# A change to a kernel

A Trainium2 kernel in Tile for eight cores. Each change is traced through the code before it is run; then its result is given, and at the end why.

## The inputs

From the reference program:

~~~python
kernel_name = 'mk_prb_d1_jaxref_r4_2a484f'
_drawn_inputs = setup_float32
def setup_float32(seed: int=0):
    np.random.seed(seed)
    _w = jnp.asarray
    def _L0_attn_setup():
        import jax, jax.numpy as jnp
        import numpy as np
        N_HEADS = 16
        D_MODEL = 256
        SEQ_LEN = 512
        BATCH = 4
        key = jax.random.key(0)
        k1, k2, k3 = jax.random.split(key, 3)
        std = 1.0 / np.sqrt(D_MODEL)
        x = jax.random.normal(k1, (BATCH, SEQ_LEN, D_MODEL), dtype=jnp.float32)
        w_qkv = std * jax.random.normal(k2, (D_MODEL, 3 * D_MODEL), dtype=jnp.float32)
        w_o = std * jax.random.normal(k3, (D_MODEL, D_MODEL), dtype=jnp.float32)
        return {'x': x, 'w_qkv': w_qkv, 'w_o': w_o}
    _L0_attn_in = _L0_attn_setup()
    def _L0_ffn_setup():
        import jax, jax.numpy as jnp
        import numpy as np
        B, T, C, E, K, CAP, H = (8, 512, 256, 8, 2, 1024, 1024)
        key = jax.random.key(0)
        ks = jax.random.split(key, 6)
        s = 0.02
        return {'x': jax.random.normal(ks[0], (B, T, C), jnp.float32), 'rw1': s * jax.random.normal(ks[1], (C, H), jnp.float32), 'rb1': jnp.zeros((H,), jnp.float32), 'rw2': s * jax.random.normal(ks[2], (H, E), jnp.float32), 'rb2': jnp.zeros((E,), jnp.float32), 'ew1': s * jax.random.normal(ks[3], (E, C, H), jnp.float32), 'eb1': jnp.zeros((E, H), jnp.float32), 'ew2': s * jax.random.normal(ks[4], (E, H, C), jnp.float32), 'eb2': jnp.zeros((E, C), jnp.float32)}
    _L0_ffn_in = _L0_ffn_setup()
    _d = {'L0_attn_x': _L0_attn_in['x'], 'L0_attn_w_qkv': _L0_attn_in['w_qkv'], 'L0_attn_w_o': _L0_attn_in['w_o'], 'L0_ffn_rw1': _L0_ffn_in['rw1'], 'L0_ffn_rb1': _L0_ffn_in['rb1'], 'L0_ffn_rw2': _L0_ffn_in['rw2'], 'L0_ffn_rb2': _L0_ffn_in['rb2'], 'L0_ffn_ew1': _L0_ffn_in['ew1'], 'L0_ffn_eb1': _L0_ffn_in['eb1'], 'L0_ffn_ew2': _L0_ffn_in['ew2'], 'L0_ffn_eb2': _L0_ffn_in['eb2']}
    _x0 = _d['L0_attn_x']
    _d['L0_attn_x'] = jax.random.normal(jax.random.fold_in(jax.random.key(0), 1), (8, 1024, 256), dtype=_x0.dtype)
    del _x0
    return _d
def setup_float32(seed=0):
    import zlib
    import numpy as np
    out = dict(_drawn_inputs(seed))
    spreads = {'L0_ffn_rb1': (0.0, 0.1),
     'L0_ffn_rb2': (0.0, 0.1),
     'L0_ffn_eb1': (0.0, 0.423),
     'L0_ffn_eb2': (0.0, 0.1)}
    factors = {}
    for name, (base, spread) in spreads.items():
        noise = np.random.default_rng([zlib.crc32(name.encode()), seed]).standard_normal(out[name].shape)
        drawn = base * np.exp(spread * noise) if base else spread * noise
        out[name] = jnp.asarray(drawn.astype(out[name].dtype))
    for name, factor in factors.items():
        out[name] = (out[name] * factor).astype(out[name].dtype)
    return out
def setup_inputs():
    return {k: jnp.asarray(v).astype(jnp.bfloat16) for k, v in setup_float32(0).items()}
~~~

## The kernel

This version passes the check below.

~~~python
import contextlib
import concourse.bass as bass
import concourse.tile as tile
from concourse import mybir
from concourse.masks import make_identity
from concourse.libnrt import PhysicalAddress
from concourse.replica_groups import get_dma_mask_from_physical, logical_to_physical_core_id
F32 = mybir.dt.float32
BF = mybir.dt.bfloat16
I32 = mybir.dt.int32
U32 = mybir.dt.uint32
ALU = mybir.AluOpType
ACTF = mybir.ActivationFunctionType
AX = mybir.AxisListType
GROUPS = [list(range(8))]
def input_shard_spec():
    ax = ("core_a", "core_b", "hbm")
    return {
        "L0_attn_x": (ax, None, None),
        "L0_ffn_ew1": (ax, None, None),
        "L0_ffn_eb1": (ax, None),
        "L0_ffn_ew2": (ax, None, None),
        "L0_ffn_eb2": (ax, None),
    }
def kernel(tc, ins, outs):
    nc = tc.nc
    out = outs[0]
    x = ins["L0_attn_x"]
    wqkv = ins["L0_attn_w_qkv"]
    wo = ins["L0_attn_w_o"]
    rw1, rb1, rw2, rb2 = (ins["L0_ffn_" + k] for k in ("rw1", "rb1", "rw2", "rb2"))
    ew1, eb1, ew2, eb2 = (ins["L0_ffn_" + k] for k in ("ew1", "eb1", "ew2", "eb2"))
    with contextlib.ExitStack() as st:
        cp = st.enter_context(tc.tile_pool(name="cp", bufs=1))
        wk = st.enter_context(tc.tile_pool(name="wk", bufs=2))
        ptp = st.enter_context(tc.tile_pool(name="ptp", bufs=6))
        dp = st.enter_context(tc.tile_pool(name="dp", bufs=1, space=bass.MemoryType.DRAM))
        ps_r = st.enter_context(tc.psum_pool(name="ps_r", bufs=7))
        ps_o = st.enter_context(tc.psum_pool(name="ps_o", bufs=1))
        st.enter_context(tc.manual_schedule(engines={mybir.EngineType.PE}))
        def bank(shape, dtype=F32):
            return ps_r.tile(shape, dtype, name="bk", tag="r")
        def heat(t, n):
            for _ in range(n):
                nc.tensor.matmul(t[:], lhsT=ones[:], rhs=ones512[:], start=True, stop=True)
        nc.scalar.preload_act_table_set("natural_log_exp_and_others")
        x8 = cp.tile([128, 8, 256], BF, name="x8")
        xsrc = x[:, :, :].rearrange("o (t p) c -> p (o t) c", p=128)
        nc.sync.dma_start(out=x8[:, 0:4, :], in_=xsrc[:, 0:4, :])
        nc.scalar.dma_start(out=x8[:, 4:8, :], in_=xsrc[:, 4:8, :])
        wqkv_s = cp.tile([128, 2, 768], BF, name="wqkv_s")
        nc.sync.dma_start(out=wqkv_s[:], in_=wqkv[:, :].rearrange("(c p) n -> p c n", p=128))
        rw1_s = cp.tile([128, 2, 1024], BF, name="rw1_s")
        nc.sync.dma_start(out=rw1_s[:], in_=rw1[:, :].rearrange("(c p) n -> p c n", p=128))
        rb1_b = cp.tile([128, 8], BF, name="rb1_b")
        nc.sync.dma_start(out=rb1_b[:], in_=rb1[:].rearrange("(p k) -> p k", k=8))
        rw2_s = cp.tile([128, 8, 8], BF, name="rw2_s")
        nc.sync.dma_start(out=rw2_s[:], in_=rw2[:, :].rearrange("(p k) e -> p k e", k=8))
        rb2_b = cp.tile([128, 8], BF, name="rb2_b")
        nc.sync.dma_start(out=rb2_b[:], in_=rb2[:].rearrange("(o e) -> o e", o=1).to_broadcast([128, 8]))
        eb1_b = cp.tile([128, 8], BF, name="eb1_b")
        nc.sync.dma_start(out=eb1_b[:], in_=eb1[:, :].rearrange("o (p k) -> p (o k)", k=8))
        eb2_b = cp.tile([128, 256], BF, name="eb2_b")
        nc.sync.dma_start(out=eb2_b[:], in_=eb2[:, :].to_broadcast([128, 256]))
        ew1_s = cp.tile([128, 2, 1024], BF, name="ew1_s")
        nc.sync.dma_start(out=ew1_s[:], in_=ew1[:, :, :].rearrange("o (c p) n -> p (o c) n", p=128))
        ew2_s = cp.tile([128, 8, 256], BF, name="ew2_s")
        nc.sync.dma_start(out=ew2_s[:], in_=ew2[:, :, :].rearrange("o (p k) c -> p (o k) c", k=8))
        wo_s = cp.tile([128, 2, 256], BF, name="wo_s")
        nc.sync.dma_start(out=wo_s[:], in_=wo[:, :].rearrange("(c p) n -> p c n", p=128))
        pid = nc.partition_id()
        eps = cp.tile([128, 1], F32, name="eps")
        nc.vector.memset(eps[:], 1e-5)
        ident = cp.tile([128, 128], BF, name="ident")
        make_identity(nc, ident[:])
        V = cp.tile([128, 8, 16, 17], BF, name="V")
        nc.vector.memset(V[:, :, :, 16:17], 1.0)
        ones512 = cp.tile([128, 512], BF, name="ones512")
        nc.vector.memset(ones512[:], 1.0)
        ones = ones512[:, 0:128]
        mk65 = cp.tile([128, 65], BF, name="mk65")
        nc.vector.memset(mk65[:], 0.0)
        rmask = cp.tile([128, 8, 64], F32, name="rmask")
        nc.vector.memset(rmask[:], 1.0)
        nc.vector.memset(rmask[:, :, 0:1], 0.0)
        own = cp.tile([128, 1], F32, name="own")
        nc.vector.tensor_copy(out=own[:], in_=rmask[:, bass.ds(pid, 1), 0])
        eb1_f = cp.tile([128, 8], F32, name="eb1_f")
        tri_le = cp.tile([128, 128], BF, name="tri_le")
        nc.gpsimd.affine_select(out=tri_le[:], in_=ones[:], pattern=[[1, 128]], base=0, channel_multiplier=-1,
                                compare_op=ALU.is_ge, fill=0.0)
        tri_gt = cp.tile([128, 128], BF, name="tri_gt")
        nc.gpsimd.affine_select(out=tri_gt[:], in_=ones[:], pattern=[[-1, 128]], base=-1, channel_multiplier=1,
                                compare_op=ALU.is_ge, fill=0.0)
        umat = cp.tile([128, 128], BF, name="umat")
        nc.gpsimd.memset(umat[:], -1.0)
        nc.gpsimd.affine_select(out=umat[:], in_=umat[:], pattern=[[-1, 128]], base=0, channel_multiplier=1,
                                compare_op=ALU.is_ge, fill=0.0)
        emap = cp.tile([128, 8, 8], F32, name="emap")
        nc.gpsimd.iota(emap[:], pattern=[[0, 8], [-1, 8]], base=8, channel_multiplier=0, allow_small_or_imprecise_dtypes=True)
        eoff = cp.tile([128, 8, 8], F32, name="eoff")
        nc.gpsimd.iota(eoff[:], pattern=[[1024, 8], [0, 8]], base=0, channel_multiplier=0, allow_small_or_imprecise_dtypes=True)
        iota_s = cp.tile([64, 1024], F32, name="iota_s")
        nc.gpsimd.iota(iota_s[:], pattern=[[1, 1024]], base=0, channel_multiplier=0, allow_small_or_imprecise_dtypes=True)
        scol = cp.tile([128, 8], F32, name="scol")
        nc.gpsimd.iota(scol[:], pattern=[[128, 8]], base=0, channel_multiplier=1, allow_small_or_imprecise_dtypes=True)
        gi = cp.tile([64, 1], I32, name="gi")
        nc.gpsimd.iota(gi[:], pattern=[[0, 1]], base=0, channel_multiplier=1)
        gm = cp.tile([64, 1], I32, name="gm")
        nc.vector.tensor_single_scalar(out=gm[:], in_=gi[:], scalar=7, op=ALU.bitwise_and)
        rt = cp.tile([64, 2], BF, name="rt")
        nc.vector.tensor_scalar(out=rt[:, 0:1], in0=gm[:], scalar1=0.0, scalar2=None, op0=ALU.is_equal)
        nc.vector.tensor_scalar(out=rt[:, 1:2], in0=rt[:, 0:1], scalar1=-8.0, scalar2=1.0, op0=ALU.mult, op1=ALU.add)
        nc.vector.memset(rt[0:1, :], 0.0)
        w4 = wqkv_s[:].rearrange("p c (h k) -> p c h k", k=48)
        wq_s = cp.tile([128, 2, 16, 32], BF, name="wq_s")
        nc.gpsimd.tensor_copy(out=wq_s[:], in_=w4[:, :, :, 0:32])
        wk_s = cp.tile([128, 2, 16, 32], BF, name="wk_s")
        wk_copy = nc.gpsimd.tensor_copy(out=wk_s[:], in_=w4[:, :, :, 16:48])
        def evac(on_act, o, i):
            if on_act:
                nc.scalar.copy(out=o, in_=i)
            else:
                nc.vector.tensor_copy(out=o, in_=i)
        xn = cp.tile([128, 8, 256], BF, name="xn")
        xnT = cp.tile([128, 2, 1024], BF, name="xnT")
        mvs, rss = {}, {}
        def ln_stats(h):
            stats = wk.tile([128, 4, 6], F32, name="stats")
            mvs[h] = wk.tile([128, 4, 2], F32, name="mv")
            for t in range(4):
                nc.vector.bn_stats(out=stats[:, t, :], in_=x8[:, 4 * h + t, :])
            for t in range(4):
                nc.vector.bn_aggr(out=mvs[h][:, t, :], in_=stats[:, t, :])
        def ln_rstd(h):
            rss[h] = wk.tile([128, 4], F32, name="rs")
            nc.scalar.activation(out=rss[h][:], in_=mvs[h][:, :, 1], func=ACTF.Ln, bias=eps[:])
            nc.scalar.activation(out=rss[h][:], in_=rss[h][:], func=ACTF.Exp, scale=-0.5)
        def ln_apply(h):
            for t in range(4):
                nc.vector.tensor_scalar(out=xn[:, 4 * h + t, :], in0=x8[:, 4 * h + t, :], scalar1=mvs[h][:, t, 0:1],
                                        scalar2=rss[h][:, t:t + 1], op0=ALU.subtract, op1=ALU.mult)
        def xn_transpose(h):
            pts = [bank([128, 512], BF) for _ in range(2)]
            for c in range(2):
                for t in range(4):
                    nc.tensor.transpose(pts[c][:, t * 128:(t + 1) * 128], xn[:, 4 * h + t, c * 128:(c + 1) * 128], ident[:])
            return pts
        def xn_evac(h, pts):
            for c in range(2):
                evac(c == 0, xnT[:, c, 512 * h:512 * h + 512], pts[c][:])
        warm = bank([128, 512])
        heat(warm, 12)
        with tc.manual_schedule(engines={mybir.EngineType.DVE, mybir.EngineType.Activation}):
            ln_stats(0)
            ln_rstd(0)
            ln_apply(0)
            pts0 = xn_transpose(0)
            ln_stats(1)
            xn_evac(0, pts0)
            ln_rstd(1)
            ln_apply(1)
        xn_all = dp.tile([8192, 256], BF, name="xn_all")
        with tc.collective(replica_groups=GROUPS, shared_outs=[xn_all[:]], sems=1, stream="x") as cc:
            (recv,) = cc.sems
            inc = cc.remote_dma_broadcast_einops(xn_all[:].rearrange("(r p c) f -> p r (c f)", r=8, p=128),
                                                 xn[:].rearrange("p c f -> p (c f)"), remote_sem=recv,
                                                 repeat="R p f -> S p R f")
            cc.wait_inc(recv, inc, acquire=[xn_all[:]])
        QK = [cp.tile([128, 1024], BF, name=f"QK{g}") for g in range(4)]
        KV = [cp.tile([128, 1024], BF, name=f"KV{g}") for g in range(4)]
        def proj(g, hh, which, on_act=False):
            dst, w = ((QK, wq_s), (KV, wk_s))[which]
            pp = bank([128, 512])
            for c in range(2):
                nc.tensor.matmul(pp[:], lhsT=w[:, c, 4 * g:4 * g + 4, :].rearrange("p h k -> p (h k)"),
                                 rhs=xnT[:, c, 512 * hh:512 * hh + 512], start=c == 0, stop=c == 1)
            evac(on_act, dst[g][:, 512 * hh:512 * hh + 512], pp[:])
            if hh:
                for a in range(4):
                    nc.sync.dma_start(out=KV[g][32 * a:32 * a + 16, 512:1024], in_=QK[g][32 * a + 16:32 * a + 32, 512:1024])
        def vproj(t2, on_act=False):
            pv_ = bank([128, 2, 256])
            for i in range(2):
                t = 2 * t2 + i
                for c in range(2):
                    nc.tensor.matmul(pv_[:, i, :], lhsT=xnT[:, c, t * 128:(t + 1) * 128],
                                     rhs=w4[:, c, :, 32:48], start=c == 0, stop=c == 1)
            evac(on_act, V[:, 2 * t2:2 * t2 + 2, :, 0:16], pv_[:].rearrange("p t (h d) -> p t h d", d=16))
        big = cp.tile([128, 16384], BF, name="big")
        rhT = big[:, 0:8192].rearrange("p (k n) -> p k n", k=8)
        hT = big[:, 8192:16384].rearrange("p (k n) -> p k n", k=8)
        allfin = big[:].rearrange("p (t r c) -> p t r c", t=4, r=8)
        def ffn1(w, b, src, dst, hh, k, on_act=False):
            w_v = w[:].rearrange("p c (m k) -> p c k m", k=8)
            pp = bank([128, 512])
            for c in range(2):
                nc.tensor.matmul(pp[:], lhsT=w_v[:, c, k, :], rhs=src[:, c, 512 * hh:512 * hh + 512],
                                 start=c == 0, stop=c == 1)
            if on_act:
                return nc.scalar.activation(out=dst[:, k, 512 * hh:512 * hh + 512], in_=pp[:], func=ACTF.Relu, bias=eb1_f[:, k:k + 1])
            return nc.vector.tensor_scalar(out=dst[:, k, 512 * hh:512 * hh + 512], in0=pp[:], scalar1=b[:, k:k + 1],
                                           scalar2=0.0, op0=ALU.add, op1=ALU.max)
        L = cp.tile([128, 8, 8], F32, name="L")
        def logits(t):
            pl = bank([128, 512])
            heat(pl, 1 if t > 3 else 0)
            pl = pl[:, 0:8]
            for k in range(8):
                nc.tensor.matmul(pl, lhsT=rhT[:, k, t * 128:(t + 1) * 128], rhs=rw2_s[:, k, :], start=k == 0, stop=k == 7)
            nc.vector.tensor_tensor(out=L[:, t, :], in0=pl, in1=rb2_b[:], op=ALU.add)
        oh = cp.tile([128, 2, 8, 8], F32, name="oh")
        mine = cp.tile([128, 8, 8], BF, name="mine")
        every = cp.tile([128, 8, 64], BF, name="every")
        ev = every[:].rearrange("p r (e t) -> p e r t", e=8)
        pg = cp.tile([128, 2, 8], F32, name="pg")
        def route():
            def pick(src, i):
                m = cp.tile([128, 8], F32, name=f"m{i}")
                nc.vector.tensor_reduce(out=m[:], in_=src[:], axis=AX.X, op=ALU.max)
                k = cp.tile([128, 8, 8], F32, name=f"k{i}")
                nc.vector.tensor_tensor(out=k[:], in0=src[:], in1=m[:].unsqueeze(2).to_broadcast([128, 8, 8]), op=ALU.is_equal)
                nc.vector.tensor_tensor(out=k[:], in0=k[:], in1=emap[:], op=ALU.mult)
                km = cp.tile([128, 8], F32, name=f"km{i}")
                nc.vector.tensor_reduce(out=km[:], in_=k[:], axis=AX.X, op=ALU.max)
                nc.vector.tensor_tensor(out=oh[:, i], in0=k[:], in1=km[:].unsqueeze(2).to_broadcast([128, 8, 8]), op=ALU.is_equal)
                return m
            m1 = pick(L, 0)
            L2 = cp.tile([128, 8, 8], F32, name="L2")
            nc.vector.scalar_tensor_tensor(out=L2[:], in0=oh[:, 0], scalar=-1e30, in1=L[:], op0=ALU.mult, op1=ALU.add)
            m2 = pick(L2, 1)
            T["routed"] = nc.vector.tensor_tensor(out=mine[:].rearrange("p e t -> p t e"), in0=oh[:, 0], in1=oh[:, 1], op=ALU.add)
            with tc.collective(replica_groups=GROUPS, shared_outs=[every[:]], sems=1) as cc:
                (recv,) = cc.sems
                inc = cc.remote_dma_broadcast_einops(every[:], mine[:].rearrange("p e t -> p (e t)"), remote_sem=recv,
                                                     repeat="R p f -> S p R f")
                cc.wait_inc(recv, inc, acquire=[every[:]])
            ew = cp.tile([128, 8], F32, name="ew")
            nc.vector.tensor_tensor(out=ew[:], in0=m2[:], in1=m1[:], op=ALU.subtract)
            nc.scalar.activation(out=ew[:], in_=ew[:], func=ACTF.Exp)
            nc.vector.tensor_scalar(out=pg[:, 0, :], in0=ew[:], scalar1=1.0, scalar2=None, op0=ALU.add)
            nc.vector.reciprocal(out=pg[:, 0, :], in_=pg[:, 0, :])
            nc.vector.tensor_tensor(out=pg[:, 1, :], in0=pg[:, 0, :], in1=ew[:], op=ALU.mult)
        def expert_slots():
            nc.vector.tensor_copy(out=mk65[:, 1:65].rearrange("p (r t) -> p r t", t=8),
                                  in_=ev[:, bass.ds(pid, 1), :, :].rearrange("p o r t -> p (o r) t"))
            ex = cp.tile([128, 64], BF, name="ex")
            nc.vector.tensor_tensor_scan(out=ex[:], data0=ones[:, 0:64], data1=mk65[:, 0:64], initial=0.0,
                                         op0=ALU.mult, op1=ALU.add)
            pc = bank([128, 512])
            heat(pc, 2)
            pc = pc[0:64, 0:130]
            nc.tensor.matmul(pc[:, 0:128], lhsT=mk65[:, 1:65], rhs=tri_le[:], start=True, stop=False)
            nc.tensor.matmul(pc[:, 0:128], lhsT=mk65[:, 0:64], rhs=tri_gt[:], start=False, stop=True)
            nc.tensor.matmul(pc[:, 128:129], lhsT=ex[:], rhs=ones[:, 0:1], start=True, stop=True)
            tp = cp.tile([64, 1], F32, name="tp")
            nc.vector.tensor_copy(out=tp[:], in_=pc[:, 128:129])
            dC = cp.tile([64, 128], BF, name="dC")
            nc.vector.tensor_copy(out=dC[:], in_=pc[:, 0:128])
            S = cp.tile([64, 1024], BF, name="S")
            for h in range(2):
                step_s = nc.vector.tensor_scalar(out=S[:, 512 * h:512 * h + 512], in0=iota_s[:, 512 * h:512 * h + 512], scalar1=tp[:],
                                        scalar2=None, op0=ALU.is_ge)
            with tc.issue_after(step_s.ins):
                guard_max(0)
            yield 3
            pr = bank([128, 8, 2])
            for hi in range(8):
                nc.tensor.matmul(pr[:, hi, :], lhsT=S[:, hi * 128:hi * 128 + 128], rhs=rt[:], start=True, stop=True)
            cnt = cp.tile([128, 8], F32, name="cnt")
            rowb = cp.tile([128, 8], F32, name="rowb")
            nc.vector.tensor_copy(out=rowb[:], in_=pr[:, :, 1])
            nc.vector.scalar_tensor_tensor(out=rowb[:], in0=pr[:, :, 0], scalar=1024.0, in1=rowb[:], op0=ALU.mult, op1=ALU.add)
            idx = [cp.tile([128, 4], U32, name=f"idx{h}") for h in range(2)]
            for h in range(2):
                pgc = bank([128, 4, 128])
                for i in range(4):
                    hi = 4 * h + i
                    nc.tensor.matmul(pgc[:, i, :], lhsT=S[:, hi * 128:hi * 128 + 128], rhs=dC[:], start=True, stop=True)
                for i in range(4):
                    hi = 4 * h + i
                    junk = wk.tile([128, 128], BF, name="junk")
                    nc.vector.tensor_scalar(out=junk[:], in0=pgc[:, i, :], scalar1=scol[:, hi:hi + 1], scalar2=0.0,
                                            op0=ALU.is_le, op1=ALU.add, accum_out=cnt[:, hi:hi + 1])
                hs = slice(4 * h, 4 * h + 4)
                idf = wk.tile([128, 4], F32, name="idf")
                nc.vector.scalar_tensor_tensor(out=idf[:], in0=cnt[:, hs], scalar=8.0, in1=rowb[:, hs], op0=ALU.mult, op1=ALU.add)
                T["idx_ins"] = nc.vector.tensor_scalar(out=idx[h][:], in0=idf[:], scalar1=8191.0, scalar2=None, op0=ALU.min)
                for i in range(4):
                    nc.gpsimd.indirect_dma_start(out=xg[:, 4 * h + i, :], out_offset=None, in_=xn_all[:],
                                                 in_offset=bass.IndirectOffsetOnAxis(ap=idx[h][:, i:i + 1], axis=0))
                yield 1.5
        def owner_slots():
            pa = bank([128, 512])
            nc.tensor.matmul(pa[:], lhsT=ones[:], rhs=ev, start=True, stop=True)
            pb = bank([128, 8, 8])
            nc.tensor.matmul(pb[:].rearrange("p e t -> p (e t)"), lhsT=umat[:], rhs=mine[:].rearrange("p e t -> p (e t)"),
                             start=True, stop=True)
            incl = cp.tile([128, 8, 64], F32, name="incl")
            nc.vector.tensor_tensor_scan(out=incl[:].rearrange("p e t -> p (e t)"), data0=rmask[:].rearrange("p e t -> p (e t)"),
                                         data1=pa[:], initial=0.0, op0=ALU.mult, op1=ALU.add)
            posO = cp.tile([128, 8, 8], F32, name="posO")
            nc.vector.tensor_tensor(out=posO[:], in0=incl[:, :, bass.ds(pid * 8, 8)], in1=pb[:], op=ALU.add)
            keep = cp.tile([128, 8, 8], F32, name="keep")
            nc.vector.tensor_scalar(out=keep[:], in0=posO[:], scalar1=1024.0, scalar2=None, op0=ALU.is_lt)
            pq = cp.tile([128, 8, 8], F32, name="pq")
            nc.vector.tensor_scalar(out=pq[:], in0=posO[:], scalar1=1023.0, scalar2=None, op0=ALU.min)
            nc.vector.tensor_tensor(out=pq[:], in0=pq[:], in1=eoff[:], op=ALU.add)
            tmp = cp.tile([128, 2, 8, 8], F32, name="tmp")
            nc.vector.tensor_tensor(out=tmp[:], in0=oh[:], in1=pq[:].rearrange("p e t -> p t e").unsqueeze(1).to_broadcast([128, 2, 8, 8]), op=ALU.mult)
            s = cp.tile([128, 2, 8], F32, name="s")
            nc.vector.tensor_reduce(out=s[:], in_=tmp[:], axis=AX.X, op=ALU.add)
            tmp2 = cp.tile([128, 2, 8, 8], F32, name="tmp2")
            nc.vector.tensor_tensor(out=tmp2[:], in0=oh[:], in1=keep[:].rearrange("p e t -> p t e").unsqueeze(1).to_broadcast([128, 2, 8, 8]), op=ALU.mult)
            w = cp.tile([128, 2, 8], F32, name="w")
            nc.vector.tensor_reduce(out=w[:], in_=tmp2[:], axis=AX.X, op=ALU.add)
            nc.vector.tensor_tensor(out=w[:], in0=w[:], in1=pg[:], op=ALU.mult)
            si = cp.tile([128, 2, 8], I32, name="si")
            nc.vector.tensor_copy(out=si[:], in_=s[:])
            parts = []
            for i, (sh1, op1, msk, op2) in enumerate((
                    (0x300, ALU.bitwise_and, 3, ALU.logical_shift_left),
                    (0x1C00, ALU.bitwise_and, 2, ALU.arith_shift_right),
                    (0x7F, ALU.bitwise_and, 1, ALU.logical_shift_left),
                    (7, ALU.arith_shift_right, 1, ALU.bitwise_and))):
                q = cp.tile([128, 2, 8], I32, name=f"q{i}")
                nc.vector.tensor_scalar(out=q[:], in0=si[:], scalar1=sh1, scalar2=msk, op0=op1, op1=op2)
                parts.append(q)
            rows = cp.tile([128, 2, 8], I32, name="rows")
            nc.vector.tensor_tensor(out=parts[0][:], in0=parts[0][:], in1=parts[1][:], op=ALU.bitwise_or)
            nc.vector.tensor_tensor(out=parts[2][:], in0=parts[2][:], in1=parts[3][:], op=ALU.bitwise_or)
            T["rows_ins"] = nc.vector.tensor_tensor(out=rows[:], in0=parts[0][:], in1=parts[2][:], op=ALU.bitwise_or)
            T["rows"], T["w"] = rows, w
        def weight_diag(t):
            for k in range(2):
                gs.tensor_scalar(out=dg[:, k, t, :], in0=ident[:], scalar1=T["w"][:, k, t:t + 1], scalar2=1.0, op0=ALU.mult, op1=ALU.mult)
        eo = cp.tile([128, 8, 256], BF, name="eo")
        eo_all = dp.tile([8192, 256], BF, name="eo_all")
        eo_v = eo_all[:].rearrange("(q r p c) f -> q p r (c f)", q=4, r=8, p=128)
        xg = cp.tile([128, 8, 256], BF, name="xg")
        xgT = cp.tile([128, 2, 1024], BF, name="xgT")
        gk = cp.tile([128, 8, 2, 256], BF, name="gk")
        dg = cp.tile([128, 2, 8, 128], BF, name="dg")
        fin = cp.tile([128, 8, 256], BF, name="fin")
        atq = cp.tile([128, 8, 256], BF, name="atq")
        ov = out[:, :, :].rearrange("b (t p) c -> p t b c", p=128)
        T = {}
        def xg_transpose(hh):
            for c in range(2):
                pt = bank([128, 512], BF)
                for t in range(4):
                    nc.tensor.transpose(pt[:, t * 128:(t + 1) * 128], xg[:, 4 * hh + t, c * 128:(c + 1) * 128], ident[:])
                nc.vector.tensor_copy(out=xgT[:, c, 512 * hh:512 * hh + 512], in_=pt[:])
        def ffn2(c2, cc):
            pe2 = bank([128, 2, 256])
            for i in range(2):
                c = 2 * c2 + i
                if i:
                    yield 1.5
                for k in range(8):
                    nc.tensor.matmul(pe2[:, i, :], lhsT=hT[:, k, c * 128:(c + 1) * 128], rhs=ew2_s[:, k, :],
                                     start=k == 0, stop=k == 7)
            nc.vector.tensor_tensor(out=eo[:, 2 * c2:2 * c2 + 2, :], in0=pe2[:],
                                    in1=eb2_b[:].unsqueeze(1).to_broadcast([128, 2, 256]), op=ALU.add)
            T["eo_inc"] = cc.remote_dma_broadcast_einops(eo_v[c2], eo[:, 2 * c2:2 * c2 + 2, :].rearrange("p c f -> p (c f)"),
                                                         remote_sem=cc.sems[c2], repeat="R p f -> S p R f")
            yield 1.5
        PIECES = [(0, 2), (2, 2), (4, 2), (6, 1), (7, 1)]
        def combine_moe(n):
            t0, nt = PIECES[n]
            pw = bank([128, nt, 256])
            for i in range(nt):
                for k in range(2):
                    nc.tensor.matmul(pw[:, i, :], lhsT=dg[:, k, t0 + i, :], rhs=gk[:, t0 + i, k, :],
                                     start=i == 0 and k == 0, stop=False)
            return pw
        def combine(n, cc, pw=None):
            t0, nt = PIECES[n]
            if t0 < 7:
                merge(t0, t0 + nt, 0, 256)
            atT = wk.tile([128, 2, nt * 128], BF, name="atT")
            pt = bank([128, 2, nt * 128], BF)
            for i in range(nt):
                for c in range(2):
                    nc.tensor.transpose(pt[:, c, i * 128:(i + 1) * 128], atq[:, t0 + i, c * 128:(c + 1) * 128], ident[:])
            nc.vector.tensor_copy(out=atT[:], in_=pt[:])
            pw = pw or combine_moe(n)
            for i in range(nt):
                for c in range(2):
                    nc.tensor.matmul(pw[:, i, :], lhsT=atT[:, c, i * 128:i * 128 + 128], rhs=wo_s[:, c, :],
                                     start=False, stop=i == nt - 1 and c == 1)
            nc.vector.tensor_tensor(out=fin[:, t0:t0 + nt, :], in0=pw[:], in1=x8[:, t0:t0 + nt, :], op=ALU.add)
            slot = allfin[:, t0 // 2, :, 256 * (t0 % 2):256 * (t0 % 2) + 256 * nt]
            for arm in tc.SwitchCoreId([mybir.EngineType.Pool]):
                rank = arm.logical % 8
                base = arm.logical - rank
                phys = [logical_to_physical_core_id(base + r, arm.node_id_4) for r in range(8)]
                masks = [get_dma_mask_from_physical(phys[r], phys[0]) for r in range(8)]
                if rank == 0:
                    if n == 0:
                        cc.wait_entry_barrier(synchronizes=[big[:]])
                    cc.wait_inc(cc.sems[n], sum(bin(m_).count("1") for m_ in masks[1:]), acquire=[slot])
                else:
                    pa = PhysicalAddress.from_phys(phys[0], node_id=arm.node_id_4)
                    cc.remote_dma(slot[:, rank], fin[:, t0:t0 + nt, :].rearrange("p t c -> p (t c)"),
                                  remote_sem=cc.sems[n], pid=pa.pnc, routing_id=pa.rid, dma_engine_mask=masks[rank])
            for t in range(t0, t0 + nt):
                nc.sync.dma_start(out=ov[:, t, 0], in_=fin[:, t, :])
                nc.sync.dma_start(out=ov[:, t, 1:8], in_=slot[:, 1:8, (t - t0) * 256:(t - t0) * 256 + 256])
        with tc.issue_after(wk_copy.ins):
            nc.gpsimd.tensor_copy(out=eb1_f[:], in_=eb1_b[:])
        slow = cp.tile([128, 8, 256], BF, name="slow")
        nc.gpsimd.memset(slow[:], 0.0)
        unsafe = cp.tile([128, 1], I32, name="unsafe")
        gs = nc.gpsimd
        def tree(buf, op):
            n = buf.shape[-1]
            while n > 1:
                n //= 2
                lo, hi = buf[..., 0:n], buf[..., n:2 * n]
                if op == ALU.max:
                    gs.tensor_tensor(out=hi, in0=hi, in1=lo, op=ALU.subtract)
                    gs.tensor_scalar(out=hi, in0=hi, scalar1=0.0, scalar2=None, op0=ALU.max)
                    gs.tensor_tensor(out=lo, in0=lo, in1=hi, op=ALU.add)
                else:
                    gs.tensor_tensor(out=lo, in0=lo, in1=hi, op=op)
        am = cp.tile([128, 4], F32, name="am")
        def guard_max(g):
            nc.vector.tensor_reduce(out=am[:, g:g + 1], in_=QK[g][:], axis=AX.X, op=ALU.max, apply_absolute_value=True)
        def guard():
            row = cp.tile([1, 4, 2, 16, 4], F32, name="row")
            nc.sync.dma_start(out=row[:].rearrange("o a w d g -> o (a w d) g"), in_=am[:])
            cst = cp.tile([128, 2], F32, name="cst")
            for i, v in enumerate((-1.0, 2.718281828459045)):
                gs.memset(cst[:, i:i + 1], v)
            pr_ = cp.tile([1, 4, 4, 16], F32, name="pr_")
            for a in range(4):
                gs.tensor_tensor(out=pr_[:, a].rearrange("o g d -> o d g"), in0=row[:, a, 0], in1=row[:, a, 1], op=ALU.mult)
            tree(pr_[:], ALU.add)
            hm = cp.tile([1, 16], F32, name="hm")
            gs.tensor_scalar(out=hm[:], in0=pr_[:, :, :, 0].rearrange("o a g -> o (a g)"), scalar1=1280.0, scalar2=None, op0=ALU.is_le)
            tree(hm[:], ALU.mult)
            flag = cp.tile([1, 1], I32, name="flag")
            gs.tensor_scalar(out=flag[:], in0=hm[:, 0:1], scalar1=-1.0, scalar2=1.0, op0=ALU.mult, op1=ALU.add)
            flag_d = dp.tile([1, 1], I32, name="flag_d")
            nc.sync.dma_start(out=flag_d[:], in_=flag[:])
            nc.sync.dma_start(out=unsafe[:], in_=flag_d[:].to_broadcast([128, 1]))
            qk_d = dp.tile([4, 128, 1024], BF, name="qk_d")
            v_d = dp.tile([16, 1024, 16], BF, name="v_d")
            s_ = cp.tile([128, 1024], F32, name="s_")
            mt = cp.tile([128, 1024], F32, name="mt")
            s0 = cp.tile([128, 1], F32, name="s0")
            kb = cp.tile([128, 2048], BF, name="kb")
            qt = cp.tile([128, 16], BF, name="qt")
            pd = cp.tile([128, 2048], F32, name="pd")
            pe = cp.tile([128, 16, 128], F32, name="pe")
            pkd = pd[:].rearrange("p (k d) -> p k d", d=16)
            pdk = pd[:].rearrange("p (d k) -> p d k", d=16)
            with tc.If(gs.value_load(flag[0:1, 0:1], min_val=0, max_val=1)):
                for g in range(4):
                    gs.dma_start(out=qk_d[g], in_=QK[g][:])
                for h in range(16):
                    gs.dma_start(out=v_d[h].rearrange("(t p) d -> p t d", p=128), in_=V[:, :, h, 0:16])
                for t in range(8):
                    n = 128 * t + 128
                    for h in range(16):
                        g, a = divmod(h, 4)
                        with nc.allow_non_contiguous_dma("head dimension of 128 tokens"):
                            gs.dma_start(out=qt[:], in_=qk_d[g, 32 * a:32 * a + 16, t * 128:t * 128 + 128].rearrange("d p -> p d"))
                        for j in range(t + 1):
                            gs.dma_start(out=kb[:].rearrange("p (d k) -> p d k", d=16),
                                         in_=qk_d[g, 32 * a + 16:32 * a + 32, j * 128:j * 128 + 128].unsqueeze(0).to_broadcast([128, 16, 128]))
                            gs.tensor_tensor(out=pkd, in0=kb[:].rearrange("p (d k) -> p k d", d=16),
                                             in1=qt[:].unsqueeze(1).to_broadcast([128, 128, 16]), op=ALU.mult)
                            tree(pkd, ALU.add)
                            gs.tensor_copy(out=s_[:, j * 128:j * 128 + 128], in_=pkd[:, :, 0])
                        gs.tensor_copy(out=s0[:], in_=s_[:, 0:1])
                        gs.tensor_scalar(out=s_[:, 0:n], in0=s_[:, 0:n], scalar1=s0[:], scalar2=None, op0=ALU.subtract)
                        if n < 1024:
                            gs.memset(s_[:, n:], 0.0)
                        last = s_[:, n - 128:n]
                        gs.affine_select(out=last, in_=last, pattern=[[-1, 128]], base=0, channel_multiplier=1,
                                         compare_op=ALU.is_ge, fill=0.0)
                        gs.tensor_copy(out=mt[:], in_=s_[:])
                        tree(mt[:], ALU.max)
                        gs.tensor_scalar(out=s_[:], in0=s_[:], scalar1=mt[:, 0:1], scalar2=None, op0=ALU.subtract)
                        gs.tensor_scalar(out=s_[:], in0=s_[:], scalar1=1.0 / 16.0, scalar2=None, op0=ALU.mult)
                        gs.tensor_tensor(out=s_[:], in0=cst[:, 1:2].to_broadcast([128, 1024]), in1=s_[:], op=ALU.pow)
                        if n < 1024:
                            gs.memset(s_[:, n:], 0.0)
                        gs.affine_select(out=last, in_=last, pattern=[[-1, 128]], base=0, channel_multiplier=1,
                                         compare_op=ALU.is_ge, fill=0.0)
                        gs.tensor_copy(out=mt[:], in_=s_[:])
                        tree(mt[:], ALU.add)
                        gs.tensor_tensor(out=mt[:, 0:1], in0=mt[:, 0:1], in1=cst[:, 0:1], op=ALU.pow)
                        for j in range(t + 1):
                            gs.dma_start(out=kb[:], in_=v_d[h:h + 1, j * 128:j * 128 + 128, :].rearrange("o k d -> o (k d)").to_broadcast([128, 2048]))
                            o_ = pdk if j else pe[:]
                            gs.tensor_tensor(out=o_, in0=kb[:].rearrange("p (k d) -> p d k", d=16),
                                             in1=s_[:, j * 128:j * 128 + 128].unsqueeze(1).to_broadcast([128, 16, 128]), op=ALU.mult)
                            if j:
                                gs.tensor_tensor(out=pe[:], in0=pe[:], in1=o_, op=ALU.add)
                        tree(pe[:], ALU.add)
                        gs.tensor_scalar(out=slow[:, t, 16 * h:16 * h + 16], in0=pe[:, :, 0], scalar1=mt[:, 0:1], scalar2=None, op0=ALU.mult)
        def merge(t0, t1, c0, c1):
            o_ = atq[:, t0:t1, c0:c1]
            nc.vector.copy_predicated(out=o_, mask=unsafe[:].unsqueeze(2).to_broadcast([128, t1 - t0, c1 - c0]), data=slow[:, t0:t1, c0:c1])
        def moe():
            for hh in range(2):
                for k in range(8):
                    ffn1(rw1_s, rb1_b, xnT, rhT, hh, k)
                    yield 1
                    if hh == 0 and k in (1, 5):
                        for wh in range(2):
                            proj(1 + (k == 5), 0, wh)
                            yield 1
                    if hh == 1 and k == 1:
                        for wh in range(2):
                            proj(3, 0, wh)
                            yield 1
                    if hh == 1 and k % 2:
                        logits(k // 2)
                        yield 0.3
            T["heat"] = 2
            for t in range(4, 8):
                logits(t)
                yield 1.5
            route()
            def late(g):
                with tc.issue_after(T["routed"].ins):
                    proj(g, 1, 0)
                    if g in (1, 2):
                        vproj(1 + g)
            late(0)
            yield 3
            late(1)
            yield 3
            slots = expert_slots()
            yield next(slots)
            late(2)
            yield next(slots)
            yield next(slots)
            late(3)
            with tc.issue_after(T["idx_ins"].ins):
                for g in (1, 2):
                    guard_max(g)
            yield 12
            T["heat"] = 0
            cc = tc.collective(replica_groups=GROUPS, shared_outs=[eo_all[:]], sems=4)
            with cc as cc:
                xg_transpose(0)
                yield 1
                for k in range(8):
                    ev_ = ffn1(ew1_s, eb1_b, xgT, hT, 0, k, k % 3 == 1 and k < 7)
                    yield 1
                    if k == 4:
                        with tc.issue_after(ev_.ins):
                            guard_max(3)
                guard()
                xg_transpose(1)
                yield 1
                for k in range(8):
                    ev_ = ffn1(ew1_s, eb1_b, xgT, hT, 1, k, k in (2, 5))
                    yield 1
                    if k in (1, 4):
                        yield from ffn2(k // 3, cc)
                        if k == 1:
                            with tc.issue_after(ev_.ins):
                                owner_slots()
                            for t in range(8):
                                weight_diag(t)
                for c2 in (2, 3):
                    yield from ffn2(c2, cc)
                for c2 in range(4):
                    cc.wait_inc(cc.sems[c2], T["eo_inc"], acquire=[eo_v[c2]])
            rows = T["rows"]
            with tc.collective(replica_groups=GROUPS, shared_outs=[big[:]], sems=5) as cc:
                yield 6
                for t in range(8):
                    for k in range(2):
                        nc.gpsimd.indirect_dma_start(out=gk[:, t, k, :], out_offset=None, in_=eo_all[:],
                                                     in_offset=bass.IndirectOffsetOnAxis(ap=rows[:, k, t:t + 1].bitcast(U32), axis=0))
                    yield 3
                    if t == 4:
                        combine(0, cc)
                    if t == 6:
                        combine(1, cc)
                yield 3
                while ("done", 5, 3) not in T:
                    yield 3
                combine(2, cc)
                yield 3
                while ("done", 6, 3) not in T:
                    yield 3
                combine(3, cc)
                pw = combine_moe(4)
                while "all_steps" not in T:
                    yield 3
                T["att_done"]()
                combine(4, cc, pw)
        steps = []
        for c, g in [(c, g) for g in range(4) for c in range(2)] + [(2, g) for g in range(4)]:
            for n in range(c + 1):
                keys = [(2 * c, 0), (2 * c + 1, 128)] if n == 0 else [(2 * n - 2, 0), (2 * n - 1, 0)]
                steps.append((g, 2 * c, 2, keys, 2 if n == 0 else 0, n == 0, n == c))
        for t in (6, 7):
            for g in range(4):
                steps.append((g, t, 1, [(j, 0) for j in (t, 0, 1, 2)], 1, True, False))
                steps.append((g, t, 1, [(j, 0) for j in range(3, t)], 0, False, True))
        def scores(step):
            g, t0, nt, keys, diag, _, _ = step
            q0, qw = 128 * t0, 128 * nt
            pT = ptp.tile([128, 4, 512], BF, name="pT", tag="pT")
            bks = [bank([128, 512]) for _ in range(4)]
            heat(bks[0], T.get("heat", 0))
            wd = 0
            for j, o in keys:
                for a in range(4):
                    nc.tensor.matmul(bks[a][:, wd:wd + qw - o], lhsT=KV[g][32 * a:32 * a + 16, j * 128:j * 128 + 128],
                                     rhs=QK[g][32 * a:32 * a + 16, q0 + o:q0 + qw], start=True, stop=True)
                wd += qw - o
            for a in range(4):
                nc.scalar.activation(out=pT[:, a, 0:wd], in_=bks[a][:, 0:wd], func=ACTF.Exp, scale=1.0 / 16.0)
            for i in range(diag):
                v = pT[:, :, 256 * i:256 * i + 128]
                if t0 < 6 and (t0, g) not in ((4, 1), (4, 2)):
                    nc.gpsimd.affine_select(out=v, in_=v, pattern=[[0, 4], [1, 128]], base=0, channel_multiplier=-1,
                                            compare_op=ALU.is_ge, fill=0.0)
                else:
                    nc.vector.tensor_tensor(out=v, in0=v, in1=tri_le[:].unsqueeze(1).to_broadcast([128, 4, 128]), op=ALU.mult)
            return (pT,)
        def values(step, pT):
            g, t0, nt, keys, _, first, last = step
            if first:
                T["po"] = ps_o.tile([128, 2, 4, 17], F32, name="po", tag="o")
            po = T["po"]
            todo, o = [], 0
            for j, skip in keys:
                for t in range(skip // 128, nt):
                    todo += [(j, t, a, o) for a in range(4)]
                    o += 128
            for n, (j, t, a, o) in enumerate(todo):
                nc.tensor.matmul(po[:, t, a, :], lhsT=pT[:, a, o:o + 128], rhs=V[:, j, 4 * g + a, :],
                                 start=first and n == 0, stop=last and n == len(todo) - 1)
            if last:
                rc = wk.tile([128, 2, 4, 1], F32, name="rc")
                nc.vector.reciprocal(out=rc[:, 0:nt], in_=po[:, 0:nt, :, 16:17])
                nc.vector.tensor_tensor(out=atq[:, t0:t0 + nt, 64 * g:64 * g + 64].rearrange("p t (a d) -> p t a d", d=16),
                                        in0=po[:, 0:nt, :, 0:16], in1=rc[:, 0:nt].to_broadcast([128, nt, 4, 16]), op=ALU.mult)
                if t0 == 7:
                    merge(t0, t0 + 1, 64 * g, 64 * g + 64)
                T["done", t0 + nt - 1, g] = True
        pending = []
        def att_done():
            while pending:
                values(*pending.pop(0))
        T["att_done"] = att_done
        for wh in range(2):
            proj(0, 0, wh, True)
        vproj(0, True)
        pending.append((steps[0], *scores(steps[0])))
        xn_evac(1, xn_transpose(1))
        vproj(1, True)
        m = moe()
        credit = 3.0
        for step in steps[1:]:
            pending.append((step, *scores(step)))
            if len(pending) > 2:
                values(*pending.pop(0))
            credit += 3.0
            while credit > 0:
                credit -= next(m)
        T["all_steps"] = True
        for _ in m:
            pass
~~~

## The check

Each version is built for the chip and then run in the instruction-level simulator with its race detector on. The run must end, and the outputs must be finite and agree with the reference within bounds. A version can fail by a data race, a semaphore race, a deadlock, NaN or inf, wrong values, a read of memory that it has not written, or a refusal by the build. The simulator fills memory that was never written with NaN and refuses most reads of bytes that still belong to an earlier tile. Tile gives a tile its slot at its first write; tiles of one tag take their slots in the order in which the code first writes them, while other ready work may be reordered; a deadlock over slots is found when the kernel is built.

## Change 1, to the kernel above

~~~diff
--- before.py
+++ after.py
@@ -35,11 +35,16 @@
         wk = st.enter_context(tc.tile_pool(name="wk", bufs=2))
         ptp = st.enter_context(tc.tile_pool(name="ptp", bufs=6))
         dp = st.enter_context(tc.tile_pool(name="dp", bufs=1, space=bass.MemoryType.DRAM))
-        ps_r = st.enter_context(tc.psum_pool(name="ps_r", bufs=7))
         ps_o = st.enter_context(tc.psum_pool(name="ps_o", bufs=1))
+        banks = st.enter_context(contextlib.ExitStack())
+        PS = {"one": banks.enter_context(tc.psum_pool(name="ps_r", bufs=7))}
         st.enter_context(tc.manual_schedule(engines={mybir.EngineType.PE}))
         def bank(shape, dtype=F32):
-            return ps_r.tile(shape, dtype, name="bk", tag="r")
+            return PS["one"].tile(shape, dtype, name="bk", tag="r")
+        def pair_banks():
+            banks.close()
+            PS["two"] = banks.enter_context(tc.psum_pool(name="ps_d", bufs=3))
+            PS["one"] = banks.enter_context(tc.psum_pool(name="ps_s", bufs=1))
         def heat(t, n):
             for _ in range(n):
                 nc.tensor.matmul(t[:], lhsT=ones[:], rhs=ones512[:], start=True, stop=True)
@@ -248,7 +253,7 @@
             nc.vector.tensor_tensor_scan(out=ex[:], data0=ones[:, 0:64], data1=mk65[:, 0:64], initial=0.0,
                                          op0=ALU.mult, op1=ALU.add)
             pc = bank([128, 512])
-            heat(pc, 2)
+            heat(pc, 4)
             pc = pc[0:64, 0:130]
             nc.tensor.matmul(pc[:, 0:128], lhsT=mk65[:, 1:65], rhs=tri_le[:], start=True, stop=False)
             nc.tensor.matmul(pc[:, 0:128], lhsT=mk65[:, 0:64], rhs=tri_gt[:], start=False, stop=True)
@@ -521,7 +526,7 @@
                     if hh == 1 and k % 2:
                         logits(k // 2)
                         yield 0.3
-            T["heat"] = 2
+            T["heat"] = 3
             for t in range(4, 8):
                 logits(t)
                 yield 1.5
@@ -574,6 +579,7 @@
                 for c2 in range(4):
                     cc.wait_inc(cc.sems[c2], T["eo_inc"], acquire=[eo_v[c2]])
             rows = T["rows"]
+            pair_banks()
             with tc.collective(replica_groups=GROUPS, shared_outs=[big[:]], sems=5) as cc:
                 yield 6
                 for t in range(8):
@@ -611,16 +617,25 @@
             g, t0, nt, keys, diag, _, _ = step
             q0, qw = 128 * t0, 128 * nt
             pT = ptp.tile([128, 4, 512], BF, name="pT", tag="pT")
-            bks = [bank([128, 512]) for _ in range(4)]
-            heat(bks[0], T.get("heat", 0))
+            if "two" in PS:
+                two = [PS["two"].tile([128, 2, 512], F32, name="bk2", tag="d") for _ in range(2)]
+                bks = [two[a // 2][:, a % 2, :] for a in range(4)]
+            else:
+                two = None
+                bks = [bank([128, 512]) for _ in range(4)]
+                heat(bks[0], T.get("heat", 0))
             wd = 0
             for j, o in keys:
                 for a in range(4):
                     nc.tensor.matmul(bks[a][:, wd:wd + qw - o], lhsT=KV[g][32 * a:32 * a + 16, j * 128:j * 128 + 128],
                                      rhs=QK[g][32 * a:32 * a + 16, q0 + o:q0 + qw], start=True, stop=True)
                 wd += qw - o
-            for a in range(4):
-                nc.scalar.activation(out=pT[:, a, 0:wd], in_=bks[a][:, 0:wd], func=ACTF.Exp, scale=1.0 / 16.0)
+            if two:
+                for a in range(2):
+                    nc.scalar.activation(out=pT[:, 2 * a:2 * a + 2, 0:wd], in_=two[a][:, :, 0:wd], func=ACTF.Exp, scale=1.0 / 16.0)
+            else:
+                for a in range(4):
+                    nc.scalar.activation(out=pT[:, a, 0:wd], in_=bks[a][:, 0:wd], func=ACTF.Exp, scale=1.0 / 16.0)
             for i in range(diag):
                 v = pT[:, :, 256 * i:256 * i + 128]
                 if t0 < 6 and (t0, g) not in ((4, 1), (4, 2)):
~~~

### Trace

1. The diff, hunk by hunk.
- Pools: `ps_r` (7 banks) moves into a nested stack `banks`, entered after `ps_o`. `bank()` now draws from `PS["one"]`. `pair_banks()` closes `ps_r` and opens `ps_d` (bufs=3) and `ps_s` (bufs=1).
- `heat(pc, 4)` replaces 2; `T["heat"] = 3` replaces 2: more matmuls into `pc` and `bks[0]`.
- `pair_banks()` is called in `moe()` before the last collective.
- `scores`: once "two" exists, two tiles [128, 2, 512] F32 with tag "d" replace four single banks, the heat is dropped, and two Exp activations replace four.

2. Heat counts. Each extra `heat` matmul writes `t[:]` with `start=True` over [128, 512] F32, which is one bank. The same tile's real matmuls follow on PE with `start=True` over the columns they use. The Trainium skill's PSUM page says `first_mm` clears the bank's bits and overwrites, and that PE matmuls complete in program order. For `pc`, columns 0:128 begin with `start=True`, and column 128 has its own start and stop. Column 129 is not read. Closed.

3. PSUM space. `ps_o` holds `po`, [128, 2, 4, 17] F32 = 544 bytes, padded to one bank, bufs=1. Before the switch: 7 + 1 = 8 banks. After it: `ps_d` has 3 slots of 2*512*4 = 4096 bytes, so 6 banks; `ps_s` has 1; `ps_o` has 1. That totals 8, which fits exactly.

4. Closing the pool. Does `banks.close()` remove a tile that is used afterwards? At the call, `ffn2` has run through c2 = 0..3, and each `pe2` was read by its `tensor_tensor`. `pt` in `xg_transpose`, `pp` in `ffn1`, and `pa` and `pb` in `owner_slots` have all had their readers written. Pending attention steps carry only `(pT,)`, an SBUF tile; their `bks` were read by the Exps inside the same `scores` call. `po` lives in `ps_o`, which stays open. No later line names an old `ps_r` tile. The nesting also holds: `ps_o` is entered before `banks`, so the closed pool is the top PSUM pool. Closed for the tiles; the new pools' first writes must be ordered after the old tiles' readers, and tile dependencies and releases are what Tile handles.

5. Paired scores. `two[a // 2][:, a % 2, :]` gives head a a 512-wide F32 row, exactly one 2 KiB bank, so no matmul crosses a bank. For a step with keys (0,0), (1,128) and nt=2: qw=256, wd runs 256 then 384. The largest wd is 512 (four keys of 128, or two of 256). Heads a=0..3 use lhsT partitions 32a, as before, and each lands in a bank of its own, so different row tiles do not share a bank. The Exp reads `two[a][:, :, 0:wd]`, shape [128, 2, wd], and writes `pT[:, 2a:2a+2, 0:wd]`, the same shape. The read covers two banks; the skill's advanced-details page allows reading multiple PSUM banks with a single instruction. Exactly columns 0:wd were written. Pair 0 is heads 0 and 1, pair 1 is heads 2 and 3, which matches `pT`'s head index. Legal and right.

6. Slots of tag "d". Each `scores` takes two of three slots, and each is released by its own Exp, which does not wait for any later PE instruction. The next call's tiles wait at most for earlier Exps. No cycle.

7. Slots of tag "r" after the switch: one. Every `bank()` user must finish with its tile before the next one is first written. In `combine(0)`: `pt` is written by transposes, read by `tensor_copy(out=atT[:], in_=pt[:])`, and only then is `pw` (from `combine_moe(0)`) written. `pt` frees after the copy, so `pw` can follow; `pw` is freed by the `fin` addition. Calls 0, 1, 2 and 3 pass no `pw`, so all four keep one tile alive at a time. These close.

8. The last piece differs. Is more than one tile of tag "r" ever alive? The lines are `pw = combine_moe(4)`, a wait on "all_steps", `T["att_done"]()`, then `combine(4, cc, pw)`. `combine_moe(4)` takes PIECES[4] = (7, 1): `pw` is [128, 1, 256] F32, and two matmuls with `stop=False` write it. That first write takes the single `ps_s` slot. Its remaining accessors are the `wo_s` matmuls in `combine(4)` and `nc.vector.tensor_tensor(out=fin[:, 7:8, :], in0=pw[:], ...)`.

9. Inside `combine(4, cc, pw)`, `pt = bank([128, 2, 128], BF)` comes from `PS["one"]`, again `ps_s`, tag "r". Its transposes are its first write, and they precede the `wo_s` matmuls in the code. `pw = pw or combine_moe(n)` keeps the tile already held. So:
- `pt`'s transposes need the slot, which `pw` holds;
- `pw` frees only after the `fin` addition;
- that addition needs the `wo_s` matmuls, whose lhsT is `atT`;
- `atT` is copied from `pt`, which needs the transposes.
The chain returns to its start.

10. Can a reordering break it? PE is under `manual_schedule`, so its order is that of the code; and even with free order, `pw` is written first among tag "r", because tiles of one tag are first written in code order. Could a slot come from `ps_d`? No: `bank` names only `PS["one"]`, and `ps_d` serves only tag "d". Before the change seven slots were available, so `pw` and `pt` could both be live.

11. Is `pair_banks()` certainly called before `combine_moe(4)`? Both lie in `moe()` in straight sequence, and the generator is drained by `for _ in m`. So the cycle does not depend on timing or on how many steps use pairs.

12. Weighing. The added heat, the pool swap, the bank layout and the wide Exp close in steps 2 to 6. The single slot with both `pw` and `pt` alive is a cycle on every schedule, met in slot allocation during the build, before any simulation. The forecast is a deadlock over slots.

Verdict before the run: it deadlocks (chance of passing: 3 in 100).

### Result

The version deadlocked.

~~~text
concourse.bass_interp.DeadlockException: Deadlock detected!
Tile bk_18075 (needed by I-18076, InstMatmult from kernel.py::390) is waiting for a slot of tag 'r' of pool 'ps_s' (bufs=1); all of that tag's slots are held by bk_18034.
If the tiles on a line above must be live at the same time, raise bufs= for their tag or give some of them another tag.
Core 0, ins I-18077, InstMatmult from kernel.py::390 deadlocked waiting for instruction I-18076, InstMatmult from kernel.py::390 to start in instruction I-18077
Core 0, ins I-18078, InstTensorCopy from kernel.py::391 deadlocked waiting for instruction I-18077, InstMatmult from kernel.py::390 to complete in instruction I-18078
Core 0, ins I-18078, InstTensorCopy from kernel.py::391 deadlocked waiting for instruction I-18076, InstMatmult from kernel.py::390 to complete in instruction I-18078
Core 0, ins I-18079, InstMatmult from kernel.py::395 deadlocked waiting for instruction I-18078, InstTensorCopy from kernel.py::391 to complete in instruction I-18079
Core 0, ins I-18079, InstMatmult from kernel.py::395 deadlocked waiting for instruction I-18077, InstMatmult from kernel.py::390 to start in instruction I-18079
Core 0, ins I-18080, InstMatmult from kernel.py::395 deadlocked waiting for instruction I-18078, InstTensorCopy from kernel.py::391 to complete in instruction I-18080
Core 0, ins I-18080, InstMatmult from kernel.py::395 deadlocked waiting for instruction I-18079, InstMatmult from kernel.py::395 to start in instruction I-18080
Core 0, ins I-18081, InstTensorTensor from kernel.py::397 deadlocked waiting for instruction I-18080, InstMatmult from kernel.py::395 to complete in instruction I-18081
Core 0, ins I-18082, BassTileSwitchBlock from kernel.py::399 deadlocked waiting for instruction I-18081, InstTensorTensor from kernel.py::397 to complete in instruction I-18082
Core 0, ins I-18595, InstDMACopy from kernel.py::413 
~~~

## Trying a fix

Steps 8 and 9 found it: bk_18034 is the early `pw` of `combine_moe(4)`, holding the one slot of `ps_s`; bk_18075 is `pt`, whose transpose I-18076 waits for it. The message is cut at line 413. `pt` needs a slot apart from `pw`.

~~~diff
--- before.py
+++ after.py
@@ -385,5 +385,8 @@
                 merge(t0, t0 + nt, 0, 256)
             atT = wk.tile([128, 2, nt * 128], BF, name="atT")
-            pt = bank([128, 2, nt * 128], BF)
+            if pw is None:
+                pt = bank([128, 2, nt * 128], BF)
+            else:
+                pt = PS["two"].tile([128, 2, nt * 128], BF, name="pt2", tag="d")
             for i in range(nt):
                 for c in range(2):
~~~

Only `combine(4, cc, pw)` passes a `pw`, after "all_steps", so its `pt` follows every score tile of tag "d" and waits only for an Exp. `pw` keeps the `ps_s` slot, and PSUM stays at 6 + 1 + 1 = 8 banks. `combine(0)` to `combine(3)` free `pt` before `pw`. The risk left is a fault hidden behind the deadlock: the pool swap, the two-bank Exp, or the smaller BF tile in a two-bank slot. Chance of passing: 86 in 100.

The patched version passed the check.

The run confirms that taking the last piece's `pt` from tag "d" cures the deadlock; the patched version was not run on a chip. It adds little order: `pt` can wait for an Exp that read a score tile, and all score tiles precede it. The early `combine_moe(4)`, the paired scores and the added heat stay, though no run tested either of the last two alone. No other call passes a `pw`, so no second place needs mending.

## Why change 1 failed

Tiles of one tag that must be live together need a slot each, since a slot is freed only after its tile's last use. The rule is that of slot allocation, applied to `bufs=1` of the new `PS["one"]`. Before the change, the seven slots of `ps_r` let the early `pw` and `pt` live at once. That the holder in the message is `pw` is read from the code, since the message gives no line for it.

On a chip. The build stops while the instructions are being ordered, so no program exists and nothing reaches a chip.

The trace in hindsight. Steps 8 to 10 decided it, and they hold. Step 7 opens with a condition, "Every `bank()` user must finish with its tile before the next one is first written"; calls 0, 1, 2 and 3 meet it, and step 8 finds that call 4 does not. The bank total of step 3 recounts to 6 + 1 + 1 = 8. The paired scores of steps 5 and 6 stay in the patched version, which passed, so the result settles them for the simulator.

To carry over. When a change cuts the slots of a shared tag, list every tile taken from it that still has a use to come when another of that tag is first written, including tiles passed on as arguments such as `pw`. Where no slot is left for the new tile, the wait is a deadlock if the held tile's last use depends on the new tile, or if `manual_schedule` fixes the order of an engine and that last use is written behind the new tile's first write on it.
